# A change to a kernel

A Trainium2 kernel in raw Bass. Each change is traced through the code before it is run; then its result is given, and at the end why.

## The inputs

From the reference program:

~~~python
kernel_name = 'mk_gps_d1_gnn_r8_bf3e38'
~~~

The reference program's inputs, by name, type and shape:

~~~text
x: float32 [1250, 768]
src: int32 [21250]
dst: int32 [21250]
L0_gnn_norm_g: float32 [768]
L0_gnn_norm_b: float32 [768]
L0_gnn_W1: float32 [768, 768]
L0_gnn_a_src1: float32 [4, 192]
L0_gnn_a_dst1: float32 [4, 192]
L0_gnn_b1: float32 [768]
L0_gnn_W2: float32 [768, 192]
L0_gnn_a_src2: float32 [2, 96]
L0_gnn_a_dst2: float32 [2, 96]
L0_gnn_b2: float32 [192]
L0_gnn_Wu: float32 [960, 768]
L0_gnn_bu: float32 [768]
L0_mix_qkv_w: float32 [768, 2304]
L0_mix_qkv_b: float32 [2304]
L0_mix_proj_w: float32 [768, 768]
L0_mix_proj_b: float32 [768]
L0_mix_fc1_w: float32 [768, 3072]
L0_mix_fc1_b: float32 [3072]
L0_mix_fc2_w: float32 [3072, 768]
L0_mix_fc2_b: float32 [768]
L0_mix_ln1_w: float32 [768]
L0_mix_ln1_b: float32 [768]
L0_mix_ln2_w: float32 [768]
L0_mix_ln2_b: float32 [768]
L0_ffn_router_w: float32 [4, 768]
L0_ffn_router_b: float32 [4]
L0_ffn_w1: float32 [4, 768, 1536]
L0_ffn_b1: float32 [4, 1536]
L0_ffn_w2: float32 [4, 1536, 768]
L0_ffn_b2: float32 [4, 768]
L0_ffn_ln_g: float32 [768]
L0_ffn_ln_b: float32 [768]
~~~

## The kernel

This version passes the check below. Parts that the changes do not touch are left out, as marked.

~~~python
from contextlib import ExitStack
import concourse.bass as bass
from concourse import mybir
N = 1250
D = 768
TP = 125
NT = N // TP
CH = 418
NCH = 3
NS = CH * NCH
CHUNKS = ((0, 418), (418, 416), (834, 416))
P = 128
# ... lines 13 to 19 left out
H1, C1 = 4, 192
H2, C2 = 2, 96
NEG = 0.2
# ... lines 23 to 25 left out
GK = 4
# ... lines 27 to 42 left out
        self.eng, self.sem, self.n = eng, sem, 0
    def link(self, ins):
        ins.then_inc(self.sem, 1)
        self.n = self.n + 1
        self.eng.wait_ge(self.sem, self.n)
# ... lines 48 to 72 left out
STEPS1, STEPS = NT * H1, NT * (H1 + H2)
# ... lines 74 to 76 left out
GROUPS = ((0, 4), (4, 8), (8, 10))
# ... lines 78 to 85 left out
    last = (t + 1) * TP - 1
# ... lines 87 to 103 left out
def every(i, first, per, job):
    if i >= first and (i - first) % per == 0 and (i - first) // per < NT:
        job((i - first) // per)
def gps_layer(nc, A, out):
    ctx = ExitStack()
    with ctx:
        sems = {}
        kept = {}
        def follow(kind, *parts):
            before = 0
# ... lines 114 to 130 stand in the diff
            name = kept.get(name, (name, 0))[0]
            if name not in sems:
                sems[name] = ctx.enter_context(nc.semaphore(name))
            return sems[name]
        def at(name, value):
            return sem(name), value + kept.get(name, (name, 0))[1]
        def sb(name, shape, dt, stack=ctx):
            return stack.enter_context(nc.sbuf_tensor(name, shape, dt))
        def dram(name, shape, dt):
            return nc.dram_tensor(name, shape, dt, kind="Internal").ap()
# ... lines 141 to 147 left out
        ident = sb("ident", [P, P], fp32)
        ones = sb("ones", [P, TP], fp32)
        ones_row = sb("ones_row", [1, P], fp32)
        tri = sb("tri", [NT, NT], fp32)
        V = sb("V", [P, NV], fp32)
        mv = sb("mv", [TP, NT, 2], fp32)
        st = sb("st", [TP, NT, 2, 6], fp32)
        ve = sb("ve", [TP, 4, NT], fp32)
        rs = sb("rs", [TP, 3, NT], fp32)
        nm = sb("nm", [TP, NT], fp32)
        S = sb("S", [TP, NT, 8], fp32)
# ... lines 159 to 167 stand in the diff
        gate = sb("gate", [P, 4], fp32)
        bdiag = sb("bdiag", [P, P], fp32)
        kdm = sb("kdm", [P, KT, NHEAD], fp32)
        zsel = sb("zsel", [NHEAD, KT, P], f32r)
        pooled = sb("pooled", [P, KT], fp32)
        psums = sb("psums", [P, NT, KT], fp32)
        rb = sb("rb", [1, EXP], fp32)
        raw = [sb(f"raw{q}", [P, D], fp32) for q in range(NRAW)]
        def _bytes(shape, dt):
            n = 1
# ... lines 178 to 197 left out
        RX = area([("X_hi", [P, KT, N], f32r), ("X_lo", [P, KT, N], f32r)],
# ... lines 199 to 227 left out
        RW = area(pages("wu", range(KT)),
# ... lines 229 to 258 left out
        sm = [RW[f"sm{q}"] for q in range(3)]
# ... lines 260 to 262 left out
        pa = ctx.enter_context(nc.psum_tensor("pa", [P, 4, 512], fp32))
        pb = ctx.enter_context(nc.psum_tensor("pb", [P, 4, 512], fp32))
# ... lines 265 to 271 left out
            return V[0:parts, ds(k + VC[name], 1)]
        def rr(i):
            return sm[2] if i == 0 else (RX["rr0"], RE["rr1"])[i % 2]
        def edge_rows(L):
            return RE["mdE"] if L == 0 else RX[f"md{L % 2}"]
        def unit(n):
            return divmod(n, NT)
        def normed(t):
            return RW[f"xs{t}"] if t in (2, 3) else RT[f"xs{t % 2}"]
        def normed_in(t):
# ... lines 282 to 289 stand in the diff
            return (pb[0:TP, 0:2, 0:HD2], pa[0:TP, 1:3, 0:HD2])[t % 2]
        def q_slot(r):
            return (r - QLAST + 2) % QRING
        def edge_sums(t):
            return pb if t == 1 else pa
        def graph_slot(u):
            return wide(pa if u >= NT - XFIRST - 1 and (u - NT + XFIRST) % 2 else pb, 0)
        def out2_bank(t):
            return (pb[0:C2, 2, :], pa[0:C2, 0, :])[t == NT - 1]
        def layer_bank(t):
            return (pb[0:TP, 1, :], pa[0:TP, 3, :])[t == NT - 1]
        def blocks_of(part):
            return (range(4), range(4, KT))[part]
        def columns(t):
            return slice(t * TP, (t + 1) * TP)
# ... lines 305 to 308 left out
        def _(sp):
# ... lines 310 to 320 left out
            sp.dma_start(vst[0:2, 2 * P:2 * P + C2], A["gnn_b2"].rearrange("(r p) -> r p", p=C2)).then_inc(sem("v_in"), 16)
            def rows_page(i, W, k, c=0):
                page_load(i, (raw[i % NRAW][:], W.rearrange("(k p) n -> k p n", p=P)[k, :, c:c + D]))
            def page_load(i, *srcs):
                if i >= NRAW:
                    sp.wait_ge(*at("bw_split", i - NRAW + 1))
                for dst, src in srcs:
                    sp.dma_start(dst, src).then_inc(sem(f"bw_in{i % NRAW}"), 16)
# ... lines 329 to 378 left out
            def count_loads(L):
                t, s = L % NT, L % 2
                if L >= 2:
                    l2, p = divmod(L - 2, NT)
                    sp.wait_ge(*at("at_mn", (STEPS1 + H2 * (p + 1)) if l2 else H1 * (p + 1)))
# ... lines 384 to 393 left out
            sp.wait_ge(*at("sn", 2))
# ... lines 395 to 401 left out
            sp.wait_ge(*at("at_st", STEPS1))
# ... lines 403 to 473 left out
            for e in range(TOPK):
                ei_ = sp.value_load(rti[0:1, e:e + 1], min_val=0, max_val=EXP - 1)
                for g in range(EXP_GROUPS):
                    G_ = MLP_GROUPS + EXP_GROUPS * e + g
                    for b in range(0 if e or g else 1, GK):
                        src = w1e[:, ds(ei_, 1), :, (GK * g + b) * P:(GK * g + b + 1) * P]
# ... lines 480 to 487 left out
                    for k in range(GK):
                        src = w2e[:, ds(ei_, 1), GK * g + k:GK * g + k + 1, :]
# ... lines 490 to 504 left out
        def _(pe):
            def token_tile(slot, t, blocks, weights, pages_=None, between=lambda k: None):
                cols = columns(t)
# ... lines 508 to 526 left out
            last.then_inc(sem("e_bb"), 1)
# ... lines 528 to 532 left out
            last.then_inc(sem("e_tr"), 1)
# ... lines 534 to 537 left out
            nc.tensor.transpose(pb[0:C2, 0, 2 * P:2 * P + 2], vst[0:2, 2 * P:2 * P + C2], ident[0:2, 0:2]).then_inc(sem("v_tr"), 1)
            pe.wait_ge(*at("e_bc", 1))
            nc.tensor.matmul(pb[0:1, 3, 0:NT], RM["bc"][:, 0:1], ident[0:NT, 0:NT], start=True, stop=True)
            nc.tensor.matmul(pb[0:1, 3, 16:16 + NT], RM["bc"][:, 2:3], ident[0:NT, 0:NT], start=True, stop=True)
            nc.tensor.matmul(pb[0:1, 3, 32:32 + NT], RM["bc"][:, 2:3], tri[:], start=True, stop=True).then_inc(sem("e_row"), 1)
# ... lines 543 to 549 left out
            def edge_counts(t):
                acc = edge_sums(t)
                if t == 1:
                    pe.wait_ge(*at("v_cp", 1))
# ... lines 554 to 569 left out
                nc.tensor.matmul(acc[0:TP, NCH - 1, 0:2], RM["D1z"][:], RM["iota"][:, 0:2], start=False, stop=True,
                                 skip_group_check=True).then_inc(sem("e_acc"), 1)
# ... lines 572 to 578 left out
            def graph_product(u, between=lambda k: None):
# ... lines 580 to 584 left out
                token_tile(graph_slot(u), u, X, wu, [PG_WU + k for k in range(KT)], between).then_inc(sem("wt_mm"), 1)
# ... lines 586 to 590 left out
            pe.wait_ge(*at("bnd", 1))
# ... lines 592 to 612 left out
            def half_tile(n, used=0):
                c, t = unit(n)
                cols, bank = columns(t), pb[0:TP, 2 + n % 2, 0:HD2]
# ... lines 616 to 637 left out
                if n == 1:
                    pe.wait_ge(*at("wt_ev", NT))
                    pe.wait_ge(*at("c0_ev", 1))
                if n >= 1:
                    spread(n - 1)
            def weights_back(i):
                pe.wait_ge(*at("at_ex", i + 1))
                for q, (a, b) in enumerate(GROUPS):
                    if i:
                        pe.wait_ge(*at("at_ev" if q else "at_e0", 2 * (i - 1) + q if q else i))
# ... lines 648 to 653 stand in the diff
                pe.wait_ge(*at("at_ev", 2 * i + 2))
                if i >= 2:
                    pe.wait_ge(*at("at_n", i - 1))
                n = C1 + 1 if layer == 1 else C2 + 1
                for j in range(NT):
                    between(j)
                    rows = G[:, j, h, :] if layer == 1 else RX["G2"][:, j, h, :]
                    last = nc.tensor.matmul(sums(i)[0:TP, 0:n], RX[f"PT{i % 2}"][:, columns(j)], rows,
                                            start=(j == 0), stop=(j == NT - 1))
                last.then_inc(sem("at_o"), 1)
            def out1_back(t):
                pe.wait_ge(*at("at_n", H1 * (t + 1)))
                if t:
                    pe.wait_ge(*at("o1_lo", t))
                six_transposes(pb[:, 2, :], pb[:, 3, :], RX[f"out1_{t % 2}"][:]).then_inc(sem("o1_tr"), 1)
            def last_back(part):
                t = NT - 1
                pe.wait_ge(*at("at_n", H1 * (t + 1) - 1 + part))
                if part == 0:
                    pe.wait_ge(*at("o1_lo", t))
                for m in blocks_of(part):
                    last = nc.tensor.transpose(six(pb[:, 2, :], pb[:, 3, :], m), RX[f"out1_{t % 2}"][:, m * P:(m + 1) * P], ident[0:TP, 0:TP])
                last.then_inc(sem("o1_tr"), 1)
            def second_layer(t):
                pe.wait_ge(*at("o1_lo", t + 1))
                pe.wait_ge(*at("bw_split", PG_W2 + 2))
                if t:
                    pe.wait_ge(*at("ssb2_ev", t))
                layer_products(t, range(KT)).then_inc(sem("h2_mm"), 1)
# ... lines 683 to 688 left out
            def spread2(t):
                pe.wait_ge(*at("g2_s", t + 1))
                pe.wait_ge(*at("h2_ev", t + 1))
                spread_columns(layer_bank(t), S2[:, t, :], H2).then_inc(sem("ssb2_mm"), 1)
            def out2_back(t):
                pe.wait_ge(*at("at_n", STEPS1 + H2 * (t + 1)))
# ... lines 695 to 708 left out
                            last = nc.tensor.matmul(pb[0:TP, c, 0:HD2], x_[:, g, 0:TP], w_[:, c * HD2:(c + 1) * HD2],
                                                    start=(g == 0 and n == 0), stop=(g == H2 - 1 and n == 2))
                last.then_inc(sem("wb_mm"), 1)
            pe.wait_ge(*at("g_one", 1))
            weights_back(0)
            spread(2 * NT - 1)
            weights_back(1)
            gather(0)
            pe.wait_ge(*at("ssb_ev", 2 * NT))
            gather(1)
# ... lines 719 to 741 stand in the diff
            def mix_back(t):
                pe.wait_ge(*(at("xs_a", t + 1) if t < 4 else at("xs_sc", t - 3)))
                if t:
                    pe.wait_ge(*at("xm_ev", t))
                six_transposes(pa[:, 1, :], pa[:, 2, :], normed(t)[:]).then_inc(sem("xm_tr"), 1)
            def kv_product(n):
                g, t = divmod(n, NT)
                pe.wait_ge(*at("k_ok", n + 1))
                for m in range(3):
                    last = nc.tensor.matmul(pa[:, 3 if g == 0 else 0, m * (P + 2):(m + 1) * (P + 2)], RT[f"kt{n % 2}"][:, m * P:(m + 1) * P],
                                            RT[f"vt{n % 2}"][:, m, :], start=(t == 0 and m == 0), stop=(t == NT - 1), skip_group_check=True)
# ... lines 753 to 914 left out
                last.then_inc(sem("r_log"), 1)
# ... lines 916 to 929 left out
                                     ).then_inc(sem("r_gb"), 1)
# ... lines 931 to 942 left out
        def _(pool):
# ... lines 944 to 995 left out
            g_.memset(RX["G2"][:, :, :, C2:C2 + 1], 1.0).then_inc(sem("g2_one"), 1)
# ... lines 997 to 1057 left out
            def tile_bias(t):
                pool.wait_ge(*at(f"l_in{t % 3}", 32 * (t // 3 + 1)))
                g_.tensor_tensor(RM[f"xn{t % 3}"][:], RM[f"xn{t % 3}"][:], RM["pb_row"][:], ALU.add).then_inc(sem("l_pre"), 1)
# ... lines 1061 to 1084 left out
        def _(act):
# ... lines 1086 to 1091 left out
            A_(RM["ef"][:, 0, :], RM["ei"][:, 0, :], ACT.Copy).then_inc(sem("s_f"), 1)
            act.wait_ge(*at("e_tr", 1))
            A_(RM["ec"][:, 0:4 * EW].rearrange("p (v n) -> p v n", v=4)[:, :, 0:NEP],
               pb[0:TP, 1, 0:4 * EW].rearrange("p (v n) -> p v n", v=4)[:, :, 0:NEP], ACT.Copy).then_inc(sem("e_ec"), 1)
            act.wait_ge(*at("v_tr", 1))
            A_(V[:, 0:NV1], pb[:, 0, 0:NV1], ACT.Copy)
            A_(V[:, NV1:NV1 + NV2], pb[:, 0, P:P + NV2], ACT.Copy)
            A_(V[0:C2, VC["gnn_b2"]:VC["gnn_b2"] + 2], pb[0:C2, 0, 2 * P:2 * P + 2], ACT.Copy).then_inc(sem("v_cp"), 1)
# ... lines 1100 to 1111 left out
            act.wait_ge(*at("v_cp", 1))
            act.wait_ge(*at("zsel_ok", 1))
            def moments_of(u):
# ... lines 1115 to 1119 left out
                A_(mv[:, u, 1:2], st[:, u, 0, 1:2], ACT.Copy, scale=1.0 / D).then_inc(sem("ln_mv"), 1)
# ... lines 1121 to 1124 left out
            for t in range(NT):
                tiles = ln_tiles(t)
                if tiles:
                    a, b = tiles[0], tiles[-1] + 1
                    act.wait_ge(*(at("ln_mv", b) if b <= ACT_MOMENTS else at("ln_ag", b - ACT_MOMENTS)))
                    A_(ve[:, 0, a:b], mv[:, a:b, 1], ACT.Sqrt, bias=eps["eps5"]).then_inc(sem("ln_sd"), 1)
                if t == 8:
                    act.wait_ge(*at("ln_v", 1))
                    A_(ve[:, 2, :], ve[:, 1, :], ACT.Sqrt, bias=eps["eps5"])
                    A_(ve[:, 3, :], ve[:, 1, :], ACT.Sqrt, bias=eps["eps8"]).then_inc(sem("ln_sd"), 1)
# ... lines 1135 to 1148 left out
                A_(t0[:, 0:N], t0[:, 0:N], ACT.Ln, bias=V[0:TP, VC["tiny"]:VC["tiny"] + 1]).then_inc(sem("e_ln"), 1)
                if tiles:
                    act.wait_ge(*at("ln_rs", ln_group(t)))
                    for u in tiles:
                        A_(TOK[:, u, :], TOK[:, u, :], ACT.Identity, scale=rs[:, 0, u:u + 1], bias=nm[:, u:u + 1]).then_inc(sem("ln_xn"), 1)
# ... lines 1154 to 1165 left out
            A_(w2(RE["c0"][:]), pa[0:TP, 2:4, 0:HD2], ACT.Copy).then_inc(sem("c0_ev"), 1)
            def scores_out(n):
                c, t = unit(n)
                act.wait_ge(*at("ssb_mm", n + 1))
                A_(RW["ssb"][:, 2 * c:2 * c + 2, columns(t)], pb[0:TP, n % 2, 0:2 * TP].rearrange("p (h n) -> p h n", h=2), ACT.Copy,
                   scale=-NEG).then_inc(sem("ssb_ev"), 1)
            def s_dst(i):
                layer, t, h = step_of(i)
                return Sp[:, t, h:h + 1] if layer == 1 else S2p[:, t, h:h + 1]
            def above(i):
                layer, t, h = step_of(i)
                if i >= 2:
# ... lines 1178 to 1188 stand in the diff
                A_(nb[:, 4 + j:5 + j], mx[:, j:j + 1], ACT.Relu, scale=-(1 - NEG) / NEG, bias=s_dst(i)).then_inc(sem("at_r1"), 1)
            def minus_max(i):
                j = i % 4
                act.wait_ge(*at("at_r1", i + 1))
                A_(nb[:, j:j + 1], nb[:, 4 + j:5 + j], ACT.Identity, scale=-1.0, bias=mx[:, j:j + 1]).then_inc(sem("at_nb"), 1)
            def weights(i):
                j = i % 4
                act.wait_ge(*at("at_nb", i + 1))
                act.wait_ge(*at("at_st", i + 1))
                A_(sm[i % 3][:], sm[i % 3][:], ACT.Exp, bias=nb[:, j:j + 1]).then_inc(sem("at_ex"), 1)
            def back_out(i):
                act.wait_ge(*at("at_tr", 3 * i + 1))
                if i >= 2:
                    act.wait_ge(*at("at_o", i - 1))
                A_(RX[f"PT{i % 2}"][:, 0:4 * TP], pa[0:TP, 0, 0:4 * TP], ACT.Copy).then_inc(sem("at_e0"), 1)
            def divided(i):
                layer, t, h = step_of(i)
                n = C1 if layer == 1 else C2
                j = i % 4
                act.wait_ge(*at("at_rd", i + 1))
# ... lines 1209 to 1215 stand in the diff
                    act.wait_ge(*at("h2_mm", t))
                for m in range(KT):
                    last = A_(RX["o1h"][:, m, 0:TP], six(pb[:, 2, :], pb[:, 3, :], m), ACT.Identity, bias=vcol("gnn_b1", m))
                last.then_inc(sem("o1_hi"), 1)
            def last_high(part):
                act.wait_ge(*at("o1_tr", NT + part))
                if part == 0:
                    act.wait_ge(*at("h2_mm", NT - 1))
                for m in blocks_of(part):
                    last = A_(RX["o1h"][:, m, 0:TP], six(pb[:, 2, :], pb[:, 3, :], m), ACT.Identity, bias=vcol("gnn_b1", m))
                last.then_inc(sem("o1_hi"), 1)
            def h2_out(t):
                act.wait_ge(*at("h2_mm", t + 1))
                A_(RX["G2"][:, t, :, 0:C2], layer_bank(t)[:, C1:2 * C1].rearrange("p (g n) -> p g n", g=H2), ACT.Copy).then_inc(sem("h2_lo"), 1)
            def scores2_out(t):
                act.wait_ge(*at("ssb2_mm", t + 1))
                A_(RX["ssb2"][:, :, columns(t)], layer_bank(t)[:, 0:H2 * TP].rearrange("p (h n) -> p h n", h=H2), ACT.Copy,
                   scale=-NEG).then_inc(sem("ssb2_ev"), 1)
# ... lines 1234 to 1241 left out
            for n in range(2 * NT - 1):
                scores_out(n)
                if n == NT - 1:
                    act.wait_ge(*at("ssb_ev", NT))
                    act.wait_ge(*at("sn", 1))
# ... lines 1247 to 1258 left out
            act.wait_ge(*at("sn", 2))
# ... lines 1260 to 1265 left out
            for i in range(2, STEPS1):
                divided(i - 2)
                every(i, 6, H1, out1_high)
                every(i, 8, H1, h2_out)
                if i + 1 < STEPS1:
                    least_above(i + 1)
                if i + 2 < STEPS1:
                    above(i + 2)
                if i + 1 < STEPS1:
                    minus_max(i + 1)
                back_out(i)
# ... lines 1277 to 1297 stand in the diff
                    act.dma_start(RX[f"md{L % 2}"][:], md_d[p + 2]).then_inc(sem(f"md_in{L % 2}"), 16)
            def norm_scale(t):
# ... lines 1300 to 1308 stand in the diff
                every(i - STEPS1, 0, H2, edge_load)
                every(i - STEPS1, 8, H2, norm_scale)
                if i + 2 == STEPS - H2:
                    act.wait_ge(*at("sn2l", 1))
                if i + 2 < STEPS:
                    above(i + 2)
                if i + 1 < STEPS:
                    minus_max(i + 1)
                back_out(i)
                if i + 1 < STEPS:
                    weights(i + 1)
            def x_out(t):
# ... lines 1321 to 1323 left out
                for m in range(KT):
                    last = A_(RT[f"ft{t % 2}"][:, m, :], six(pa[:, 1, :], pa[:, 2, :], m), ACT.Identity,
                              scale=vcol("mix_ln1_w", m), bias=vcol("mix_ln1_b", m))
# ... lines 1327 to 1333 left out
            for n in range(2 * NT):
# ... lines 1335 to 1337 left out
                A_(kx[:], kx[:], ACT.Relu).then_inc(sem("k_act"), 1)
                if n + 2 < NT:
                    x_out(n + 2)
            def q_parts(r):
# ... lines 1342 to 1346 left out
                A_(RE[f"qr{r % 2}"][:, 0:w], pb[:, r % 2, 0:w], ACT.Relu, bias=vcol("mix_qkv_b", m)).then_inc(sem("q_e"), 1)
# ... lines 1348 to 1359 left out
            def root(tag, t, name, first=0):
                act.wait_ge(*at(f"{tag}_ag", t + 1 - first))
                A_(ve[:, 3, t:t + 1], mv[:, t, 1:2], ACT.Sqrt, bias=eps[name]).then_inc(sem(f"{tag}_sd"), 1)
            def normal(tag, t, out_, in_):
                act.wait_ge(*at(f"{tag}_rs", t + 1))
                A_(out_, in_, ACT.Identity, scale=rs[:, 0, t:t + 1], bias=nm[:, t:t + 1]).then_inc(sem(f"{tag}_xh"), 1)
            def l_features(t):
# ... lines 1367 to 1369 left out
                for m in range(KT):
                    last = A_(RM[f"ftl{t % 2}"][:, m, :], six(*apply_banks(t), m), ACT.Identity,
                              scale=vcol("mix_ln2_w", m), bias=vcol("mix_ln2_b", m))
# ... lines 1373 to 1457 left out
        def _(dve):
# ... lines 1459 to 1481 left out
            v.tensor_scalar(bc[:, 2:3], bc[:, 5:6], -8388608.0, None, ALU.add).then_inc(sem("e_bc"), 1)
            dve.wait_ge(*at("e_row", 1))
            v.tensor_copy(bnd[:].rearrange("p (a b) -> p a b", b=NT),
                          pb[0:1, 3, 0:48].rearrange("p (a b) -> p a b", b=16)[:, :, 0:NT]).then_inc(sem("bnd"), 1)
# ... lines 1486 to 1512 left out
            def token_norms(t):
# ... lines 1514 to 1518 left out
                v.scalar_tensor_tensor(out=nm[:, a:b], in0=mv[:, a:b, 0], scalar=1.0 if b <= ACT_MOMENTS else -1.0, in1=rs[:, 0, a:b],
                                       op0=ALU.mult, op1=ALU.mult).then_inc(sem("ln_rs"), 1)
            def graph_rows(u):
# ... lines 1522 to 1525 left out
                v.tensor_tensor(w2(xu[:]), graph_slot(u), w2(xu[:]), ALU.add).then_inc(sem("wt_ev"), 1)
            def edge_table(t):
                mds = RM[f"mds{t % 2}"]
                dve.wait_ge(*at("e_ln", t + 1))
                v.tensor_tensor(mds[:], mds[:], RM[f"t0_{t % 2}"][:, 0:N], ALU.subtract).then_inc(sem("e_md"), 1)
# ... lines 1531 to 1534 left out
            def page_low(i, pair, gain=1.0):
                dve.wait_ge(*at("bw_hi", i + 1))
                v.scalar_tensor_tensor(out=pair[1][:], in0=raw[i % NRAW][:], scalar=gain, in1=pair[0][:].bitcast(fp32),
                                       op0=ALU.mult, op1=ALU.subtract).then_inc(sem("bw_split"), 1)
            dve.wait_ge(*at("bnd", 1))
            dve.wait_ge(*at("e_ec", 1))
# ... lines 1541 to 1543 left out
            for t in range(NT):
# ... lines 1545 to 1554 left out
                if t == 7:
                    ch.link(v.tensor_tensor(ve[:, 1, :], mv[:, :, 1], rs[:, 0, :], ALU.mult))
                    v.tensor_tensor(ve[:, 1, :], ve[:, 1, :], rs[:, 0, :], ALU.mult).then_inc(sem("ln_v"), 1)
                if t == 8:
                    dve.wait_ge(*at("ln_sd", 4))
                    v.reciprocal(rs[:, 1:3, :], ve[:, 2:4, :]).then_inc(sem("ln_r"), 1)
                if t == 3:
                    dve.wait_ge(*at("bu_in", 32))
                    v.tensor_tensor(RE["bu"][:], RE["bu"][:], RE["xu1"][:], ALU.add).then_inc(sem("bu_ok"), 1)
# ... lines 1564 to 1570 left out
            def gained_page(k):
                i = PG_W1 + k
                dve.wait_ge(*at("bw_hi", i + 1))
                if k == 0:
                    v.tensor_scalar(RE["c0w"][:], raw[i % NRAW][:], vcol("gnn_norm_b", k), None, ALU.mult).then_inc(sem("c0_w"), 1)
                else:
                    dve.wait_ge(*at("c0_w", k))
                    v.scalar_tensor_tensor(out=RE["c0w"][:], in0=raw[i % NRAW][:], scalar=vcol("gnn_norm_b", k), in1=RE["c0w"][:],
                                           op0=ALU.mult, op1=ALU.add).then_inc(sem("c0_w"), 1)
# ... lines 1580 to 1595 left out
            dve.wait_ge(*at("ln_r", 1))
# ... lines 1597 to 1599 left out
            def head_rows(n):
                c, t = unit(n)
                dve.wait_ge(*at("g_mm", n + 1))
                v.scalar_tensor_tensor(out=G[:, t, 2 * c:2 * c + 2, 0:C1], in0=pb[0:TP, 2 + n % 2, 0:HD2].rearrange("p (h n) -> p h n", h=2),
                                       scalar=rs[:, 1, t:t + 1], in1=RE["c0"][:, c * HD2:(c + 1) * HD2].rearrange("p (h n) -> p h n", h=2),
                                       op0=ALU.mult, op1=ALU.add).then_inc(sem("g_ev"), 1)
# ... lines 1606 to 1608 left out
                for k in range(2):
                    for h in (2 * c, 2 * c + 1):
                        last = v.scalar_tensor_tensor(out=RE["pr"][:, 2 * k + h % 2, :], in0=G[:, t, h, 0:C1], scalar=1.0,
                                                      in1=RE["a1"][:, k, h * C1:(h + 1) * C1], op0=ALU.mult, op1=ALU.mult,
                                                      accum_out=S[:, t, 4 * k + h:4 * k + h + 1])
                    if k == 0:
                        last.then_inc(sem("g_s"), 1)
                if t == NT - 1:
                    ch.link(last)
                    v.tensor_scalar(Sp[:, :, 2 * c:2 * c + 2], S[:, :, 4 + 2 * c:6 + 2 * c], 1 - NEG, None, ALU.mult).then_inc(sem("sn"), 1)
            def masked(i):
                layer, t, h = step_of(i)
                L = t if layer == 1 else NT + t
                if h == 0:
# ... lines 1623 to 1650 stand in the diff
                v.scalar_tensor_tensor(out=sm[i % 3][:], in0=sm[i % 3][:], scalar=-1.0, in1=rr(i)[:], op0=ALU.mult, op1=ALU.add
                                       ).then_inc(sem("at_st"), 1)
            def back_out(i):
                if i >= 2:
                    dve.wait_ge(*at("at_o", i - 1))
                for q, (a, b) in enumerate(GROUPS):
                    if q:
                        dve.wait_ge(*at("at_tr", 3 * i + q + 1))
                        v.tensor_copy(RX[f"PT{i % 2}"][:, a * TP:b * TP], pa[0:TP, q, 0:(b - a) * TP]).then_inc(sem("at_ev"), 1)
            def denominator(i):
                layer, t, h = step_of(i)
                n = C1 if layer == 1 else C2
                j = i % 4
                dve.wait_ge(*at("at_o", i + 1))
                v.reciprocal(rden[:, j:j + 1], sums(i)[0:TP, n:n + 1]).then_inc(sem("at_rd"), 1)
# ... lines 1666 to 1671 left out
            def last_low(part):
                dve.wait_ge(*at("o1_hi", NT + part))
# ... lines 1674 to 1677 left out
            def scores2(t):
                rows = RX["G2"][:, t, :, 0:C2]
                dve.wait_ge(*at("h2_lo", t + 1))
                v.tensor_tensor(rows, layer_bank(t)[:, 0:C1].rearrange("p (g n) -> p g n", g=H2), rows, ALU.add).then_inc(sem("h2_ev"), 1)
# ... lines 1682 to 1684 left out
                for k in range(2):
                    for h in range(H2):
                        last = v.scalar_tensor_tensor(out=RX["pr2"][:, 2 * k + h, :], in0=RX["G2"][:, t, h, 0:C2], scalar=1.0,
                                                      in1=RE["a2"][:, 2 * k + h, :], op0=ALU.mult, op1=ALU.mult,
                                                      accum_out=S2[:, t, 2 * k + h:2 * k + h + 1])
# ... lines 1690 to 1699 left out
            def graph_out(t):
# ... lines 1701 to 1703 left out
                v.tensor_tensor(w2(xw[:]), pb[0:TP, 0:2, 0:HD2], w2(xw[:]), ALU.add).then_inc(sem("xg_ev"), 1)
# ... lines 1705 to 1713 left out
            masked(2)
            back_out(1)
            slopes(2)
            masked(3)
            for i in range(2, STEPS1):
                denominator(i - 2)
                if i + 1 < STEPS1:
                    slopes(i + 1)
                back_out(i)
                if i + 2 < STEPS1:
# ... lines 1724 to 1746 stand in the diff
                back_out(i)
                if i + 2 < STEPS:
                    masked(i + 2)
                every(i - STEPS1, 5, H2, out2_low)
                every(i - STEPS1, 7, H2, graph_out)
            def split_tile(t, ft, ready, done):
                cols = columns(t)
                dve.wait_ge(*at(ready, t + 1))
                ch.link(v.tensor_copy(X_hi[:, :, cols], ft))
                v.tensor_tensor(X_lo[:, :, cols], ft, X_hi[:, :, cols].bitcast(fp32), ALU.subtract).then_inc(sem(done), 1)
            denominator(STEPS - 2)
# ... lines 1758 to 1767 left out
            for n in range(2 * NT):
# ... lines 1769 to 1775 left out
                v.tensor_tensor(vt[:, :, 0:P], pb[0:TP, 2 * u + 1, 0:HD2].rearrange("p (m n) -> p m n", n=P),
                                RT[f"kvb{g}"][:, 1, :].rearrange("p (m n) -> p m n", n=P), ALU.add).then_inc(sem("kv_ev"), 1)
# ... lines 1778 to 1780 left out
                v.scalar_tensor_tensor(out=kt[:], in0=ke[:], scalar=1.0, in1=kx[:], op0=ALU.min, op1=ALU.add).then_inc(sem("k_ok"), 1)
                if n == NT:
                    dve.wait_ge(*at("kvp", NT))
                    v.tensor_copy(RT["KVf"][:, 0:3, :], pa[:, 3, 0:3 * (P + 2)].rearrange("p (m n) -> p m n", m=3)).then_inc(sem("kvf"), 1)
            dve.wait_ge(*at("kvp", 2 * NT))
            v.tensor_copy(RT["KVf"][:, 3:6, :], pa[:, 0, 0:3 * (P + 2)].rearrange("p (m n) -> p m n", m=3)).then_inc(sem("kvf"), 1)
            def queries(r):
# ... lines 1788 to 1795 left out
                v.tensor_tensor(ql, qe, qh.bitcast(fp32), ALU.subtract).then_inc(sem("q_lo"), 1)
            def denominators(c):
# ... lines 1798 to 1804 left out
                v.tensor_tensor(zl, zr, zh.bitcast(fp32), ALU.subtract).then_inc(sem("z_ok"), 1)
            def attended(r):
# ... lines 1807 to 1812 left out
                v.tensor_tensor(X_lo[:, m, o:o + w], at_, X_hi[:, m, o:o + w].bitcast(fp32), ALU.subtract).then_inc(sem("att"), 1)
# ... lines 1814 to 1829 left out
            def scales(tag, t, sign=-1.0):
                dve.wait_ge(*at(f"{tag}_sd", t + 1))
                v.reciprocal(rs[:, 0, t:t + 1], ve[:, 3, t:t + 1]).then_inc(sem(f"{tag}_rc"), 1)
                dve.wait_ge(*at(f"{tag}_rc", t + 1))
                v.scalar_tensor_tensor(out=nm[:, t:t + 1], in0=mv[:, t, 0:1], scalar=sign, in1=rs[:, 0, t:t + 1],
                                       op0=ALU.mult, op1=ALU.mult).then_inc(sem(f"{tag}_rs"), 1)
            def residual(t):
                dve.wait_ge(*at("l_xh", t + 1))
                v.tensor_tensor(TK[:, t, :], TK[:, t, :], RM[f"xg{t % 3}"][:], ALU.add).then_inc(sem("l_tok"), 1)
            for t in range(NT):
                dve.wait_ge(*at("pj_mm", t + 1))
                dve.wait_ge(*at("l_pre", t + 1))
                v.tensor_tensor(w2(TK[:, t, :]), project_slot(t), w2(RM[f"xn{t % 3}"][:]), ALU.add).then_inc(sem("l_x1"), 1)
# ... lines 1843 to 1934 left out
            def out_bias(e):
                row = RW[f"b2r{e}"]
                def add(n):
# ... lines 1938 to 2011 left out
~~~

## The check

Each version is built for the chip and then run in the instruction-level simulator with its race detector on. The run must end, and the outputs must be finite and agree with the reference within bounds. A version can fail by a data race, a semaphore race, a deadlock, NaN or inf, wrong values, a read of memory that it has not written, or a refusal by the build. The simulator fills memory that was never written with NaN and refuses most reads of bytes that still belong to an earlier tile.

## Change 1, to the kernel above

~~~diff
--- before.py
+++ after.py
@@ -114,17 +114,18 @@
             for name, n in parts:
                 kept[name] = (kind, before)
                 before += n
-        follow("pe_once", ("e_bb", 1), ("e_tr", 1), ("v_tr", 1), ("e_row", 1), ("r_log", 1), ("r_gb", 1))
+        follow("pe_once", ("e_bb", 1), ("e_tr", 1), ("v_tr", 1), ("e_row", 1), ("tb0", 1), ("tb1", 1), ("r_log", 1), ("r_gb", 1))
         follow("pe_rows", ("wt_mm", NT), ("g_mm", 2 * NT), ("kv_mm", 2 * NT), ("qg_mm", QJOBS), ("pj_mm", NT))
         follow("pe_side", ("c0_mm", 1), ("ssb_mm", 2 * NT), ("ssb2_mm", NT), ("xm_tr", NT), ("l_tr", NT), ("y_tr", NT))
         follow("pe_sums", ("e_acc", NT), ("at_o", STEPS), ("kvp", 2 * NT))
         follow("pe_back", ("at_tr", 3 * STEPS), ("q_ap", QJOBS))
         follow("pe_out", ("o1_tr", NT + 1), ("o2_tr", NT))
         follow("pe_layer", ("h2_mm", NT), ("wb_mm", NT))
-        follow("dve_once", ("e_f", 1), ("e_cmm", 2), ("e_bc", 1), ("bnd", 1), ("ln_v", 1), ("ln_r", 1), ("sn", 2), ("sn2", 1), ("at_m0", 1), ("sn2l", 1), ("kvf", 2),
+        follow("dve_once", ("e_f", 1), ("e_cmm", 2), ("e_bc", 1), ("bnd", 1), ("ln_v", 1), ("ln_r", 1), ("sn", 2), ("sn2", 1), ("ma0", 1), ("na0", 1), ("sa0", 1), ("ma1", 1), ("na1", 1), ("sa1", 1), ("nl0", 1), ("nl1", 1), ("ev0", 1), ("ev1", 1),
+               ("sn2l", 1), ("kvf", 2),
                ("r_pool", 1), ("r_idx", 1), ("r_d", 1), ("r_gates", 1), ("f_last", 1))
         follow("dve_rows", ("wt_ev", NT), ("g_ev", 2 * NT), ("h2_ev", NT), ("xg_ev", NT), ("kv_ev", 2 * NT), ("l_x1", NT), ("b2_add", 2 * NT), ("f_cn", NT))
-        follow("act_once", ("s_f", 1), ("e_ec", 1), ("v_cp", 1), ("at_r0", 1), ("xs_a", 4))
+        follow("act_once", ("s_f", 1), ("e_ec", 1), ("v_cp", 1), ("ra0", 1), ("xa0", 1), ("ra1", 1), ("xa1", 1), ("xs_a", 4))
         for k in ("st", "ag", "rc", "sd", "rs", "xh"):
             follow(f"norm_{k}", (f"l_{k}", NT), (f"y_{k}", NT), (f"f_{k}", NT))
         def sem(name):
@@ -159,9 +160,9 @@
         Sp = sb("Sp", [TP, NT, 4], fp32)
         S2 = sb("S2", [TP, NT, 4], fp32)
         S2p = sb("S2p", [TP, NT, 2], fp32)
-        mx = sb("mx", [TP, 5], fp32)
+        mx = sb("mx", [TP, 8], fp32)
         nb = sb("nb", [TP, 8], fp32)
-        rden = sb("rden", [TP, 4], fp32)
+        rden = sb("rden", [TP, 8], fp32)
         rt = sb("rt", [1, 64], fp32)
         rti = sb("rti", [1, 16], u32)
         bnd = sb("bnd", [1, 3 * NT], i32)
@@ -282,8 +283,12 @@
             return (f"xs_in{t}", 16) if t in (2, 3) else (f"xs_in{t % 2}", 16 * len([u for u in range(t % 2, t + 1, 2) if u not in (2, 3)]))
         def part_of(part):
             return (slice(0, (NT - 1) * TP), slice((NT - 1) * TP, N))[part]
+        def both_parts(s):
+            return RX["pr2"][:, 2 * s:2 * s + 2, :].rearrange("p a n -> p (a n)")
         def sums(i):
             return (pa[:, 3, :], pb[:, 0 if i < STEPS1 else 3, :])[i % 2]
+        def early_sums(s):
+            return pb[0:TP, s, :]
         def apply_banks(r):
             return ((pb[:, 2, :], pb[:, 3, :]), (pa[:, 0, :], pa[:, 3, :]))[r % 2]
         def project_slot(t):
@@ -648,6 +653,34 @@
                     for j in range(a, b):
                         last = nc.tensor.transpose(pa[0:TP, q, (j - a) * TP:(j - a + 1) * TP], sm[i % 3][:, columns(j)], ident[0:TP, 0:TP])
                     last.then_inc(sem("at_tr"), 1)
+            def weights_back_part(s, part):
+                i = STEPS1 + s
+                if part:
+                    pe.wait_ge(*at("at_ex", i + 1))
+                    nc.tensor.transpose(pb[0:TP, 2 + s, 0:TP], sm[i % 3][:, columns(NT - 1)], ident[0:TP, 0:TP]).then_inc(sem(f"tb{s}"), 1)
+                    return
+                pe.wait_ge(*at(f"xa{s}", 1))
+                for q, (a, b) in enumerate(GROUPS):
+                    pe.wait_ge(*at("at_ev" if q else "at_e0", 2 * (i - 1) + q if q else i))
+                    for j in range(a, min(b, NT - 1)):
+                        last = nc.tensor.transpose(pa[0:TP, q, (j - a) * TP:(j - a + 1) * TP], sm[i % 3][:, columns(j)], ident[0:TP, 0:TP])
+                    last.then_inc(sem("at_tr"), 1)
+            def gather_part(s, part, between=lambda j: None):
+                i = STEPS1 + s
+                if part:
+                    pe.wait_ge(*at(f"ev{s}", 1))
+                    j = NT - 1
+                    nc.tensor.matmul(early_sums(s)[:, P:P + C2 + 1], RX[f"PT{i % 2}"][:, columns(j)], RX["G2"][:, j, s, :], start=True, stop=True,
+                                     skip_group_check=True).then_inc(sem("at_o"), 1)
+                    return
+                pe.wait_ge(*at("at_e0", i + 1))
+                pe.wait_ge(*at("at_ev", 2 * i + 2))
+                pe.wait_ge(*at("at_n", STEPS1))
+                pe.wait_ge(*at("ssb2_ev", NT - 1))
+                for j in range(NT - 1):
+                    between(j)
+                    nc.tensor.matmul(early_sums(s)[:, 0:C2 + 1], RX[f"PT{i % 2}"][:, columns(j)], RX["G2"][:, j, s, :],
+                                     start=(j == 0), stop=(j == NT - 2), skip_group_check=True)
             def gather(i, between=lambda j: None):
                 layer, t, h = step_of(i)
                 pe.wait_ge(*at("at_e0", i + 1))
@@ -719,23 +752,34 @@
             for i in range(2, STEPS1):
                 every(i, 10, H1, spread2)
                 weights_back(i)
-                if i > 2:
+                if i == STEPS1 - 1:
+                    second_layer(NT - 2)
+                    gather(i - 1, lambda j: spread2(NT - 2) if j == NT // 2 else None)
+                elif i > 2:
                     gather(i - 1)
                 every(i, 5, H1, out1_back)
-                every(i, 7, H1, second_layer)
-            last_back(0)
-            gather(STEPS1 - 1, lambda j: spread2(NT - 2) if j == NT // 2 else None)
+                if i < STEPS1 - 1:
+                    every(i, 7, H1, second_layer)
+            gather(STEPS1 - 1, lambda j: last_back(0) if j == NT // 2 else None)
+            weights_back_part(0, 0)
+            last_back(1)
             pe.wait_ge(*at("o1_lo", NT))
             layer_products(NT - 1, blocks_of(0))
-            last_back(1)
             pe.wait_ge(*at("o1_lo", NT + 1))
             layer_products(NT - 1, blocks_of(1)).then_inc(sem("h2_mm"), 1)
-            spread2(NT - 1)
-            pe.wait_ge(*at("ssb2_ev", NT))
             pe.wait_ge(*at("g2_one", 1))
-            for i in range(STEPS1, STEPS):
+            gather_part(0, 0, lambda j: spread2(NT - 1) if j == NT // 2 else None)
+            weights_back_part(1, 0)
+            weights_back_part(0, 1)
+            gather_part(1, 0)
+            weights_back_part(1, 1)
+            gather_part(0, 1)
+            gather_part(1, 1)
+            for i in range(STEPS1 + 2, STEPS):
+                if i == STEPS1 + 2:
+                    pe.wait_ge(*at("ev1", 1))
                 weights_back(i)
-                if STEPS1 < i:
+                if STEPS1 + 2 < i:
                     gather(i - 1)
                 every(i - STEPS1, 4, H2, out2_back)
                 every(i - STEPS1, 6, H2, out2_wu)
@@ -1178,11 +1222,24 @@
                     act.wait_ge(*at("at_st", i - 1))
                 src = RW["ssb"][:, h, :] if layer == 1 else RX["ssb2"][:, h, :]
                 A_(rr(i)[:], src, ACT.Relu, scale=-(1 - NEG) / NEG, bias=s_dst(i)).then_inc(sem("at_r"), 1)
-            def above_part(part):
-                i, cols = STEPS1, part_of(part)
+            def above_part(s, part):
+                i, cols = STEPS1 + s, part_of(part)
                 act.wait_ge(*at("at_st", i - 1))
                 act.wait_ge(*at("ssb2_ev", NT - 1 + part))
-                A_(rr(i)[:, cols], RX["ssb2"][:, 0, cols], ACT.Relu, scale=-(1 - NEG) / NEG, bias=s_dst(i)).then_inc(sem(("at_r0", "at_r")[part]), 1)
+                A_(rr(i)[:, cols], RX["ssb2"][:, s, cols], ACT.Relu, scale=-(1 - NEG) / NEG, bias=s_dst(i)
+                   ).then_inc(sem("at_r" if part else f"ra{s}"), 1)
+            def weights_part(s, part):
+                i, cols = STEPS1 + s, part_of(part)
+                new, old, ratio = nb[:, i % 4:i % 4 + 1], rden[:, 4 + s:5 + s], rden[:, 6 + s:7 + s]
+                if part:
+                    act.wait_ge(*at(f"nl{s}", 1))
+                    act.wait_ge(*at("at_st", i + 1))
+                    A_(ratio, old, ACT.Exp, scale=-1.0, bias=new)
+                    A_(sm[i % 3][:, cols], sm[i % 3][:, cols], ACT.Exp, bias=new).then_inc(sem("at_ex"), 1)
+                    return
+                act.wait_ge(*at(f"na{s}", 1))
+                act.wait_ge(*at(f"sa{s}", 1))
+                A_(sm[i % 3][:, cols], sm[i % 3][:, cols], ACT.Exp, bias=old).then_inc(sem(f"xa{s}"), 1)
             def least_above(i):
                 j = i % 4
                 act.wait_ge(*at("at_mn", i + 1))
@@ -1209,7 +1266,8 @@
                 if t >= 2 and h == 0:
                     act.wait_ge(*at("o1_tr" if layer == 1 else "o2_tr", t - 1))
                 dst = (RX if layer == 1 else RW)[f"out{layer}_{t % 2}"][:, h * n:(h + 1) * n]
-                A_(dst, sums(i)[0:TP, 0:n], ACT.Identity, scale=rden[:, j:j + 1]).then_inc(sem("at_n"), 1)
+                src = both_parts(h)[:, 0:n] if STEPS1 <= i < STEPS1 + 2 else sums(i)[0:TP, 0:n]
+                A_(dst, src, ACT.Identity, scale=rden[:, j:j + 1]).then_inc(sem("at_n"), 1)
             def out1_high(t):
                 act.wait_ge(*at("o1_tr", t + 1))
                 if t:
@@ -1277,21 +1335,30 @@
                 if i + 1 < STEPS1:
                     weights(i + 1)
                 every(i, 10, H1, scores2_out)
+            h2_out(NT - 2)
+            scores2_out(NT - 2)
+            act.wait_ge(*at("sn2", 1))
+            above_part(0, 0)
             divided(STEPS1 - 2)
-            h2_out(NT - 2)
             last_high(0)
-            scores2_out(NT - 2)
+            weights_part(0, 0)
             divided(STEPS1 - 1)
             last_high(1)
-            act.wait_ge(*at("sn2", 1))
-            above_part(0)
+            back_out(STEPS1)
+            above_part(1, 0)
             h2_out(NT - 1)
+            weights_part(1, 0)
             scores2_out(NT - 1)
-            above_part(1)
-            least_above(STEPS1)
-            minus_max(STEPS1)
-            weights(STEPS1)
-            above(STEPS1 + 1)
+            above_part(0, 1)
+            back_out(STEPS1 + 1)
+            weights_part(0, 1)
+            above_part(1, 1)
+            above(STEPS1 + 2)
+            weights_part(1, 1)
+            least_above(STEPS1 + 2)
+            minus_max(STEPS1 + 2)
+            weights(STEPS1 + 2)
+            above(STEPS1 + 3)
             def edge_load(p):
                 L = NT + p + 2
                 if L < 2 * NT:
@@ -1300,9 +1367,9 @@
                 if t < 4:
                     act.wait_ge(*at(*normed_in(t)))
                     A_(normed(t)[:], normed(t)[:], ACT.Copy, scale=rs[:, 2, t:t + 1]).then_inc(sem("xs_a"), 1)
-            for i in range(STEPS1, STEPS):
-                if STEPS1 + 2 <= i:
-                    divided(i - 2)
+            edge_load(0)
+            for i in range(STEPS1 + 2, STEPS):
+                divided(i - 2)
                 every(i - STEPS1, 5, H2, out2_high)
                 if i + 1 < STEPS:
                     least_above(i + 1)
@@ -1623,28 +1690,54 @@
                     dve.wait_ge(*at(f"md_in{L % 2}", 16 * (L // 2 + 1)))
                 if i >= 3:
                     dve.wait_ge(*at("at_tr", 3 * (i - 2)))
+                if i in (STEPS1 + 3, STEPS1 + 4):
+                    dve.wait_ge(*at(f"tb{i - STEPS1 - 3}", 1))
                 src = RW["ssb"][:, h, :] if layer == 1 else RX["ssb2"][:, h, :]
                 v.tensor_tensor_reduce(out=sm[i % 3][:], in0=src, in1=edge_rows(L)[:], scale=1.0, scalar=3e38,
                                        op0=ALU.add, op1=ALU.min, accum_out=mx[:, i % 4:i % 4 + 1]).then_inc(sem("at_mn"), 1)
-            def masked_part(part):
-                i, cols = STEPS1, part_of(part)
+            def masked_part(s, part):
+                i, cols = STEPS1 + s, part_of(part)
                 if part == 0:
                     dve.wait_ge(*at(f"md_in{NT % 2}", 16 * (NT // 2 + 1)))
                     dve.wait_ge(*at("at_tr", 3 * (i - 2)))
                 else:
-                    dve.wait_ge(*at("at_m0", 1))
+                    dve.wait_ge(*at(f"ma{s}", 1))
                 dve.wait_ge(*at("ssb2_ev", NT - 1 + part))
-                v.tensor_tensor_reduce(out=sm[i % 3][:, cols], in0=RX["ssb2"][:, 0, cols], in1=RX[f"md{NT % 2}"][:, cols], scale=1.0,
-                                       scalar=mx[:, 4:5] if part else 3e38, op0=ALU.add, op1=ALU.min,
-                                       accum_out=mx[:, i % 4:i % 4 + 1] if part else mx[:, 4:5]).then_inc(sem(("at_m0", "at_mn")[part]), 1)
-            def slopes_part(part):
-                i, cols = STEPS1, part_of(part)
-                dve.wait_ge(*(at("at_mn", i + 1) if part else at("at_m0", 1)))
-                dve.wait_ge(*(at("at_r", i + 1) if part else at("at_r0", 1)))
-                last = v.scalar_tensor_tensor(out=sm[i % 3][:, cols], in0=sm[i % 3][:, cols], scalar=-1.0, in1=rr(i)[:, cols],
-                                              op0=ALU.mult, op1=ALU.add)
+                v.tensor_tensor_reduce(out=sm[i % 3][:, cols], in0=RX["ssb2"][:, s, cols], in1=RX[f"md{NT % 2}"][:, cols], scale=1.0,
+                                       scalar=mx[:, 4 + s:5 + s] if part else 3e38, op0=ALU.add, op1=ALU.min,
+                                       accum_out=mx[:, i % 4:i % 4 + 1] if part else mx[:, 4 + s:5 + s]).then_inc(sem("at_mn" if part else f"ma{s}"), 1)
+            def minus_max(s, part):
+                i = STEPS1 + s
+                low = mx[:, i % 4:i % 4 + 1] if part else mx[:, 4 + s:5 + s]
+                dve.wait_ge(*(at("at_mn", i + 1) if part else at(f"ma{s}", 1)))
+                ch.link(v.tensor_scalar(mx[:, 6 + s:7 + s], low, (1 - NEG) / NEG, S2p[:, 0, s:s + 1], ALU.mult, ALU.subtract))
+                v.scalar_tensor_tensor(out=nb[:, i % 4:i % 4 + 1] if part else rden[:, 4 + s:5 + s], in0=mx[:, 6 + s:7 + s], scalar=0.0, in1=low,
+                                       op0=ALU.min, op1=ALU.add).then_inc(sem(f"nl{s}" if part else f"na{s}"), 1)
+            def slopes_part(s, part):
+                i, cols = STEPS1 + s, part_of(part)
+                dve.wait_ge(*(at("at_mn", i + 1) if part else at(f"ma{s}", 1)))
+                dve.wait_ge(*(at("at_r", i + 1) if part else at(f"ra{s}", 1)))
+                v.scalar_tensor_tensor(out=sm[i % 3][:, cols], in0=sm[i % 3][:, cols], scalar=-1.0, in1=rr(i)[:, cols],
+                                       op0=ALU.mult, op1=ALU.add).then_inc(sem("at_st" if part else f"sa{s}"), 1)
+            def back_out_part(s, part):
+                i = STEPS1 + s
+                dst = RX[f"PT{i % 2}"]
                 if part:
-                    last.then_inc(sem("at_st"), 1)
+                    dve.wait_ge(*at(f"tb{s}", 1))
+                    v.tensor_copy(dst[:, columns(NT - 1)], pb[0:TP, 2 + s, 0:TP]).then_inc(sem(f"ev{s}"), 1)
+                    return
+                dve.wait_ge(*at("at_o", i - 1))
+                dve.wait_ge(*at("at_tr", 3 * i + 2))
+                v.tensor_copy(dst[:, 4 * TP:8 * TP], pa[0:TP, 1, 0:4 * TP]).then_inc(sem("at_ev"), 1)
+                dve.wait_ge(*at("at_tr", 3 * i + 3))
+                v.tensor_copy(dst[:, columns(NT - 2)], pa[0:TP, 2, 0:TP]).then_inc(sem("at_ev"), 1)
+            def denominator_of_both(s):
+                i = STEPS1 + s
+                dve.wait_ge(*at("at_o", i + 1))
+                dve.wait_ge(*at("at_ex", i + 1))
+                ch.link(v.tensor_scalar(both_parts(s)[:, 0:C2 + 1], early_sums(s)[:, 0:C2 + 1], rden[:, 6 + s:7 + s], None, ALU.mult))
+                ch.link(v.tensor_tensor(both_parts(s)[:, 0:C2 + 1], early_sums(s)[:, P:P + C2 + 1], both_parts(s)[:, 0:C2 + 1], ALU.add))
+                v.reciprocal(rden[:, i % 4:i % 4 + 1], both_parts(s)[:, C2:C2 + 1]).then_inc(sem("at_rd"), 1)
             def slopes(i):
                 dve.wait_ge(*at("at_mn", i + 1))
                 dve.wait_ge(*at("at_r", i + 1))
@@ -1724,23 +1817,40 @@
                     masked(i + 2)
                 every(i, 6, H1, out1_low)
                 every(i, 8, H1, scores2)
-            denominator(STEPS1 - 2)
             scores2(NT - 2)
             dve.wait_ge(*at("g2_d", 1))
             v.tensor_scalar(S2p[:, 0:NT - 1, :], S2[:, 0:NT - 1, 2:4], 1 - NEG, None, ALU.mult).then_inc(sem("sn2"), 1)
+            masked_part(0, 0)
+            denominator(STEPS1 - 2)
+            dve.wait_ge(*at("sn2", 1))
+            minus_max(0, 0)
+            slopes_part(0, 0)
+            masked_part(1, 0)
+            minus_max(1, 0)
+            denominator(STEPS1 - 1)
             last_low(0)
-            denominator(STEPS1 - 1)
-            masked_part(0)
             last_low(1)
-            slopes_part(0)
+            back_out_part(0, 0)
             scores2(NT - 1)
-            masked_part(1)
-            slopes_part(1)
+            slopes_part(1, 0)
+            masked_part(0, 1)
+            minus_max(0, 1)
+            slopes_part(0, 1)
+            masked_part(1, 1)
+            minus_max(1, 1)
+            back_out_part(1, 0)
+            slopes_part(1, 1)
+            masked(STEPS1 + 2)
+            back_out_part(0, 1)
+            slopes(STEPS1 + 2)
+            back_out_part(1, 1)
             dve.wait_ge(*at("g2_d", 2))
             v.tensor_scalar(S2p[:, NT - 1, :], S2[:, NT - 1, 2:4], 1 - NEG, None, ALU.mult).then_inc(sem("sn2l"), 1)
-            masked(STEPS1 + 1)
-            for i in range(STEPS1, STEPS):
-                if STEPS1 + 2 <= i:
+            masked(STEPS1 + 3)
+            for i in range(STEPS1 + 2, STEPS):
+                if i < STEPS1 + 4:
+                    denominator_of_both(i - 2 - STEPS1)
+                else:
                     denominator(i - 2)
                 if i + 1 < STEPS:
                     slopes(i + 1)
~~~

### Trace

1. Hunks, in order.
- `follow` lists: `tb0`/`tb1` join pe_once; `ma`, `na`, `sa`, `nl`, `ev` for s=0,1 join dve_once in place of `at_m0`; `ra`, `xa` join act_once in place of `at_r0`.
- `mx` grows 5 to 8 columns, `rden` 4 to 8.
- `both_parts(s)` views `pr2`; `early_sums(s)` is `pb` bank s.
- PE: `weights_back_part`, `gather_part`; the tail of layer 1 is reordered; the layer-2 loop begins at STEPS1+2.
- ACT: `above_part(s, part)`, new `weights_part`, `divided` reads `both_parts` for two steps; the tail is reordered; `least_above`, `minus_max` and `weights` are now first called in layer 2 with STEPS1+2.
- DVE: `masked` gains a `tb` wait; a DVE `minus_max(s, part)`, `slopes_part`, `back_out_part`, `denominator_of_both`; the tail is reordered.

2. Constants. NT=10, H1=4, H2=2, so STEPS1=40 and STEPS=60. Steps 40 and 41 (t=0, h=0 and 1) take the split path; steps 42 onwards take the old path.

3. Do the shared names give correct targets? `follow` assigns each part an offset equal to the sum of the earlier counts in its list. `tb0`, `tb1` sit after `e_row` and before `r_log`, which is also the PE issue order. DVE calls run ma0, na0, sa0, ma1, na1, ... while the list reads ma0, na0, sa0, ma1, na1, sa1, nl0, nl1, ev0, ev1. In the tail sa1 (`slopes_part(1, 0)`) precedes `minus_max(0, 1)` (nl0), then nl1, ev0, ev1, then `sn2l`. On ACT: ra0, xa0, ra1, xa1. The orders agree.

4. Is the rescaling right? Early weights are exp(x+old); the ratio is `A_(ratio, old, ACT.Exp, scale=-1.0, bias=new)` = exp(new-old). `denominator_of_both` multiplies the first nine tiles' sums by it and adds the tenth. DVE `minus_max` forms min(low·(1-NEG)/NEG - S2p, 0) + low, which equals the ACT form low - Relu(-(1-NEG)/NEG·low + S2p). The algebra closes.

5. Do the transposes and evacuations count as before? `weights_back_part(s, 0)` runs three groups: j=0..3, 4..7, and `range(8, min(10, 9))` = 8. That is 3 increments of `at_tr` per step. `back_out_part` gives `at_ev` two, ACT `back_out` gives `at_e0` one, and part 1 of `gather_part` gives `at_o` one. Step 40 finishes at `at_tr` 123, `at_ev` 82, `at_e0` 41. These closed forms match what steps 42 onwards wait for.

6. Do the PSUM banks clash? `early_sums(0)` is pb bank 0, last used by step 39's sums; `pe.wait_ge(*at("at_n", STEPS1))` waits until `divided(39)` has read it. `early_sums(1)` is pb bank 1, which is also `layer_bank(8)`; `ssb2_ev` at NT-1=9 covers its last read in `scores2_out(8)`. The `tb` transposes go to pb banks 2 and 3, after `o1_lo` NT+1 and `at_ex` 41; ACT issues that Exp after `last_high(1)`, and `o1_lo` follows from `o1_hi`. Part 1 of the gather uses `start=True` at columns P.. of the same bank. The Trainium skill's PSUM page says `first_mm` clears only bits over the bank and keeps data, so finished columns 0..96 survive.

7. Does the reordered layer-1 tail block? PE at i=39 runs `weights_back(39)`, `second_layer(8)`, `gather(38)` with `spread2(8)` at j=5. `spread2(8)` needs `h2_ev` 9; DVE issues `scores2(8)` before `denominator(38)`, and ACT issues `h2_out(8)` before `divided(38)`. Then `gather(39)` holds `last_back(0)`, needing `at_n` 39 from `divided(38)`, available. `weights_back_part(0, 0)` needs `xa0`, from Exp after `na0` and `sa0`, both issued by DVE before `denominator(39)`. No cycle there.

8. Can the split steps finish? ACT `back_out(40)` needs `at_tr` 121, from PE. `spread2(9)` inside `gather_part(0, 0)` needs `scores2(9)`, which follows `back_out_part(0, 0)`; that needs `at_tr` 123, already issued by PE. `weights_part(0, 1)` needs nl0 and `at_st` 41; `weights_part(1, 1)` needs nl1 and `at_st` 42, whose DVE producer `slopes_part(1, 1)` follows `back_out_part(1, 0)`, needing `at_tr` 126 from `weights_back_part(1, 0)`. That needs `xa1`, `at_e0` 41, `at_ev` 81 and 82. All are reached. ACT goes on to its next lines.

9. The next ACT lines are `least_above(STEPS1 + 2)`, `minus_max(STEPS1 + 2)`, `weights(STEPS1 + 2)`. Who keeps `at_r1` and `at_nb` in step with i? `least_above(i)` ends in `.then_inc(sem("at_r1"), 1)`, one per call. ACT `minus_max(i)` begins `act.wait_ge(*at("at_r1", i + 1))` and ends with one `at_nb`. `weights(i)` waits `at("at_nb", i + 1)`. In the earlier version every step 0..59 called both, so step 40 waited for 41 and its own call was the 41st.

10. The new count: steps 0..39 give `at_r1` = 40. Steps 40 and 41 make neither call on ACT. Their offsets come from DVE `minus_max(s, part)`, which increments only `nl{s}` or `na{s}` plus the chain's own semaphore. `weights_part` increments only `at_ex` or `xa{s}`. `least_above(42)` raises `at_r1` to 41. `minus_max(42)` waits for 43.

11. Could an offset or rename make up the two? The `follow` lists stand in full in the diff and neither `at_r1` nor `at_nb` appears, so `at` adds 0. The first few layer-1 calls lie in lines left out, but they would need two surplus increments of each name, and neither the earlier version's one-call-per-step indexing nor any printed line shows any. The ACT helper bodies are untouched by the diff.

12. Consequence: the wait stands on ACT's in-order stream, and every later `at_r1` increment is issued behind it. `weights(42)` never runs, so `at_ex` stops at 42. PE in `weights_back(42)` waits for 43, and DVE stops in the loop once it needs ACT's `at_r` for step 43. All engines stall.

13. Weighing: the bank reuse, the order of shared names and the rescaling close. The missing increments of `at_r1` (41 against 43), and of `at_nb` behind it, hold on every schedule. No earlier fault was found in the split steps. The forecast is that the run never ends.

Verdict before the run: it deadlocks (chance of passing: 4 in 100).

### Result

The version deadlocked.

~~~text
DeadlockException: Deadlock detected!
simulate(): machine quiescent with 7 timeline(s) still parked — deadlock:
  Core 0: ACT waits for an instruction of its own.
  The program has branches, so an instruction said to be still to come may never run.
  Core 0: ACT is stuck at I-14161 (Activation, kernel.py:1250): at_r1 (Sem229) is 41 and must be >= 43. ACT I-14171 (Activation, kernel.py:1246) would add 1, but comes 6 instructions after this wait, on the same engine; 16 more instructions would add to it.
  Core 0: DVE is stuck at I-18583 (TensorScalarPtr, kernel.py:1744): at_r (Sem228) is 43 and must be >= 44. ACT I-14166 (Activation, kernel.py:1224) would add 1, but comes 3 instructions after I-14161, where ACT is stuck; 16 more instructions would add to it.
  Core 0: PE is stuck at I-3688 (EventSemaphore, just before kernel.py:654): at_ex (Sem186) is 42 and must be >= 43. ACT I-14164 (Activation, kernel.py:1255) would add 1, but comes 2 instructions after I-14161, where ACT is stuck; 17 more instructions would add to it.
  Core 0: PL is stuck at I-12545 (EventSemaphore, just before kernel.py:1032): pe_back (Sem187) is 126 and must be >= 180. PE I-3692 (Matmult, kernel.py:654) would add 1, but comes 4 instructions after I-3688, where PE is stuck; 71 more instructions would add to it.
  Core 0: SP is stuck at I-250 (DMACopy, kernel.py:429): dve_rows (Sem122) is 40 and must be >= 41. DVE I-18668 (TensorTensor, kernel.py:1797) would add 1, but comes 57 instructions after I-18583, where DVE is stuck; 89 more instructions would add to it.
~~~

## Trying a fix

Steps 9 to 11 of the trace found this fault: ACT's `minus_max(42)` waits for `at_r1` 43 while Sem229 holds 41, because steps 40 and 41 call neither ACT helper. The `at_nb` wait in `weights` has the same slip. A repair must take two from both targets for steps from 42 onwards.

~~~diff
--- before.py
+++ after.py
@@ -1247,9 +1247,9 @@
             def minus_max(i):
                 j = i % 4
-                act.wait_ge(*at("at_r1", i + 1))
+                act.wait_ge(*at("at_r1", i + 1 if i < STEPS1 else i - 1))
                 A_(nb[:, j:j + 1], nb[:, 4 + j:5 + j], ACT.Identity, scale=-1.0, bias=mx[:, j:j + 1]).then_inc(sem("at_nb"), 1)
             def weights(i):
                 j = i % 4
-                act.wait_ge(*at("at_nb", i + 1))
+                act.wait_ge(*at("at_nb", i + 1 if i < STEPS1 else i - 1))
                 act.wait_ge(*at("at_st", i + 1))
                 A_(sm[i % 3][:], sm[i % 3][:], ACT.Exp, bias=nb[:, j:j + 1]).then_inc(sem("at_ex"), 1)
~~~

Step 42 now waits for 41 on each name, its own call's count, and step 59 for 58, the full total. The waits still cover the producing instruction, so no order is loosened. The other counters, such as `at_mn`, `at_st`, `at_ex` and `at_rd`, advance once per step in the split path. What remains is a left-out wait on `at_nb` or `at_r1`, or a race or wrong value in the reordered tail that the deadlock hid. Chance of passing: 80 in 100.

The patched version passed the check.

The run confirms that two shorter waits remove the deadlock in the simulator; the patched version was not run on a chip. It cures the fault and gives up neither an overlap nor a part of the change. One added increment of each name per split step, issued on ACT before `least_above(STEPS1 + 2)`, would also make up the counts, so "must" in the try is too strong; that repair was not run. No run tested the `at_nb` line alone. "advance once per step" is false of "The other counters" as a whole: `at_tr` advances by three, `at_ev` by two.

## Why change 1 failed

The deciding rule comes from the code: a wait on a counter that only the waiting engine itself raises can ask only for increments issued before it on that queue. A chip would hang too: the Trainium skill's page on debugging hangs lists unsatisfiable semaphore waits as a cause. Before the change, ACT called both helpers for every step, so each target matched its own step's increment.

The trace in hindsight. The forecast was right. Step 10 decided it, and the message repeats its two numbers. Step 12's chain is confirmed for PE and DVE as well.

Step 11 met calls in left-out lines and bounded them by the one-increment-per-call indexing; the reported 41 settles that no surplus of `at_r1` existed. The run reached `pe_back` 126, which supports step 8's claim that the split steps can finish their transposes. The `at_nb` shortfall behind the first wait was not run. The patched version, which changes only these two waits, settles the closed doubts over banks, shared names and rescaling for the simulator only.

To carry over. When some steps of a counted loop move to a new path, list every semaphore the old helpers raised for those steps and compare what the new path gives. Where the number differs, recompute each later wait on that semaphore, whatever the form of its target, or add the missing increments. Include waits in helper bodies that the change does not touch.
